# A change to a kernel

A Trainium2 kernel in raw Bass for eight cores. Each change is traced through the code before it is run; then its result is given, and at the end why.

## The inputs

The reference program's inputs, by name, type and shape, before any split over the cores:

~~~text
L0_attn_hidden_states: float32 [4, 4096, 1024]
L0_attn_Wqkv_kernel: float32 [1024, 3072]
L0_attn_Wqkv_bias: float32 [3072]
L0_attn_Wo_kernel: float32 [1024, 1024]
L0_attn_Wo_bias: float32 [1024]
L0_attn_rope_cache: float32 [256, 32, 2]
L0_ffn_W_r: float32 [1024, 1024]
L0_ffn_W_k: float32 [1024, 1024]
L0_ffn_W_v: float32 [1024, 1024]
L0_ffn_mu_r: float32 [1024]
L0_ffn_mu_k: float32 [1024]
~~~

## The kernel

This version passes the check below. Parts that the changes do not touch are left out, as marked.

~~~python
import numpy as np
import ml_dtypes
import concourse.bass as bass
import concourse.mybir as mybir
from concourse.bass_utils import run_bass_kernel_spmd
from contextlib import ExitStack
F32 = mybir.dt.float32
F16 = mybir.dt.float16
BF16 = mybir.dt.bfloat16
AF = mybir.ActivationFunctionType
ALU = mybir.AluOpType
AX = mybir.AxisListType
AP = bass.AP
NH, HD, DM = 16, 64, 1024
NT = 18
FIRST, LAST = 2, 17
GROUPS = {1: [[0, 1], [2, 3, 4, 5], [6, 7, 8, 9], [10, 11, 12, 13], [14, 15, 16, 17]],
          3: [[2, 3], [4, 5, 6, 7], [8, 9, 10, 11], [12, 13, 14, 15], [16, 17]]}
BLOCKS = {1: ["k0", "r0", "k1", "v0", "r1", "v1", "k2", "r2", "v2", "k3", "r3", "v3", "k4", "r4", "v4"],
          3: ["k0", "r0", "v0", "k1", "r1", "v1", "k2", "r2", "v2", "k3", "r3", "v3", "k4", "r4", "v4"]}
PAIRS = {st: [(g, tl[2 * i:2 * i + 2], 256 * i) for g, tl in enumerate(GROUPS[st]) for i in range(len(tl) // 2)]
         for st in GROUPS}
PAIRS_TO = {st: [sum(1 for p in PAIRS[st] if p[0] <= g) for g in range(len(GROUPS[st]))] for st in GROUPS}
XPAR = {1: 0, 3: 1}
def units_of_ffn():
    order, kind_no = {}, {}
    for st in GROUPS:
        n, kn = 0, {"k": 0, "r": 0, "v": 0}
        for b in BLOCKS[st]:
            kind, g = b[0], int(b[1:])
            subs = range(8) if kind == "k" else [(i, js) for i in range(len(GROUPS[st][g])) for js in range(2)]
            for s in subs:
                order[st, kind, g, s] = n
                kind_no[st, kind, g, s] = kn[kind]
                n += 1
                kn[kind] += 1
        for kind in "krv":
            kind_no[st, kind, "all"] = kn[kind]
    return order, kind_no
UN, UK = units_of_ffn()
ORDER_KIND = {st: [None] * sum(1 for key in UN if key[0] == st) for st in GROUPS}
for _key, _n in UN.items():
    ORDER_KIND[_key[0]][_n] = (_key[1], UK[_key])
LN_LIST = [(1, t) for t in range(NT)] + [(2, t) for t in range(8)] + [(2, "H")] + [(2, t) for t in range(8, NT)]
LN_LIST += [(3, t) for t in range(FIRST, LAST + 1)]
LN = {key: n for n, key in enumerate(LN_LIST)}
PE_TRANSPOSED = 6
def tp_of(key):
    n = LN[key]
    if n < PE_TRANSPOSED:
        return "tev", n + 1
    return f"tp{n % 2}", 16 * ((n - PE_TRANSPOSED) // 2 + 1)
def slot(ph, t):
    return t % 8 if ph == 1 else (t + 2) % 8
def slot_counts(plan):
    count, at = [0] * 8, {}
    for ph, t in plan:
        count[slot(ph, t)] += 16
        at[ph, t] = count[slot(ph, t)]
    return at
BY_POOL = [(2, t) for t in range(NT)] + [(3, t) for t in range(FIRST, FIRST + 8)]
LD = slot_counts([(1, t) for t in range(NT)] + [(3, t) for t in range(FIRST + 8, LAST + 1)])
LD.update(slot_counts(BY_POOL))
STO = slot_counts([(1, t) for t in range(NT)] + [(3, t) for t in range(FIRST, LAST + 1)])
STO.update(slot_counts([(2, t) for t in range(FIRST, LAST + 1)]))
def ld_sem(ph, t):
    return f"{'ldg' if (ph, t) in BY_POOL else 'ld'}{slot(ph, t)}"
def sto_sem(ph, t):
    return f"{'stg' if ph == 2 else 'sto'}{slot(ph, t)}"
STEPS = 22
# ... lines 71 to 96 left out
def kv_slot(t):
    return 5 if t == 1 else t % 5
def window(i):
    return [0, 1, 2] if i == 1 else [i - 1, i, i + 1 if i < LAST else 1]
SLOT_R, SLOT_K, SLOT_V, SLOT_Q2, SLOT_K2 = 0, 1, 2, 3, 4
SLOT_V2, SLOT_O2 = SLOT_K, SLOT_R
SLOTS = {1: dict(k=SLOT_K, r=SLOT_R, v=SLOT_V), 3: dict(k=SLOT_K2, r=SLOT_Q2, v=SLOT_V)}
def build_nc():
    nc = bass.Bass("TRN2", target_bir_lowering=False)
    dt = nc.dram_tensor
    x0_d = dt("x0", [NT * 128, DM], F32, kind="ExternalInput").ap()
    wqkv_d = dt("wqkv", [DM, 3 * DM], F32, kind="ExternalInput").ap()
    wqkvb_d = dt("wqkvb", [1, 3 * DM], F32, kind="ExternalInput").ap()
    bvt_d = dt("bvt", [128, 8], F32, kind="ExternalInput").ap()
    wo_d = dt("wo", [DM, DM], F32, kind="ExternalInput").ap()
    wob_d = dt("wob", [1, DM], F32, kind="ExternalInput").ap()
    wr_d = dt("wr", [DM, DM], F32, kind="ExternalInput").ap()
    wk_d = dt("wk", [DM, DM], F32, kind="ExternalInput").ap()
    wv_d = dt("wv", [DM, DM], F32, kind="ExternalInput").ap()
    mu_d = dt("mu", [128, 16], F32, kind="ExternalInput").ap()
    cs_d = dt("cs", [128, 2, 3, 64], F32, kind="ExternalInput").ap()
    ident_d = dt("identx", [128, 128], F16, kind="ExternalInput").ap()
    gates_d = dt("gates", [128, 3, 256], BF16, kind="ExternalInput").ap()
    bsel_d = dt("bsel", [128, 1], F32, kind="ExternalInput").ap()
    out_d = dt("out", [16 * 128, DM], F32, kind="ExternalOutput").ap()
    xscr = dt("xscr", [NT * 128, DM], F32).ap()
    nscr = dt("nscr", [NT + 1, 256], F32).ap()
    st = ExitStack()
    sb = lambda n, s, d: st.enter_context(nc.sbuf_tensor(n, s, d))
    xs_sb = sb("xs_sb", [128, 8, DM], F32)
    w_sb = sb("w_sb", [128, 5, 8, DM], F16)
    ln_tm = sb("ln_tm", [128, 2, DM], F16)
    ident = sb("ident", [128, 128], F16)
    row0 = sb("row0", [128, 128], F16)
    gates_sb = sb("gates_sb", [128, 3, 256], BF16)
    mu_sb = sb("mu_sb", [128, 16], F32)
    negmu = sb("negmu", [128, 16], F32)
    bsel_sb = sb("bsel_sb", [128, 1], F32)
    bns = sb("bns", [128, 2, 12], F32)
    mv = sb("mv", [128, 4, 4], F32)
    consts = sb("consts", [128, 2], F32)
    hcol = sb("hcol", [128, 8], F16)
    knq = sb("knq", [128, NT + 1, 2], F32)
    nall = sb("nall", [128, 128, 2], F32)
    kq = sb("kq", [128, NT + 1, 2], F32)
    cb = sb("cb", [128, NT], F32)
    cbt = sb("cbt", [128, 2], F32)
    nrm = sb("nrm", [128, NH], F32)
    zs = sb("zs", [128, 2, 4], F32)
    rt = sb("rt", [128, 2, 3, 64], F16)
    ffn, att = {}, {}
    FFN_TILES = [("lnf", [128, 2, 8, 272], F16), ("d_fm", [128, 8, 256], F16),
                 ("xk1", [128, 8, 512], F16), ("xr1", [128, 8, 512], F16),
                 ("kf1", [128, 8, 512], F16), ("xk0", [128, 8, 512], F16), ("xr0", [128, 8, 512], F16),
                 ("kf0", [128, 8, 512], F16), ("th", [128, 4, DM], F32), ("t_sb", [128, 2, 512], F32)]
    ATT_TILES = [("ln2fm", [128, 2, 8, 128], F16), ("k_tm", [128, DM], F16), ("q_tm", [128, DM], F16),
                 ("krot", [128, DM], F16), ("qrot", [128, 2 * DM], F16), ("t1", [128, DM], F16),
# ... lines 154 to 159 left out
    with ExitStack() as s1:
        for n, s, d in FFN_TILES:
            ffn[n] = s1.enter_context(nc.sbuf_tensor(n, s, d))
    with ExitStack() as s2:
        for n, s, d in ATT_TILES:
            att[n] = s2.enter_context(nc.sbuf_tensor(n, s, d))
    pj = st.enter_context(nc.psum_tensor("pj", [128, 2, 512], F32))
    pv = st.enter_context(nc.psum_tensor("pv", [128, 2, 512], F32))
    sc = st.enter_context(nc.psum_tensor("sc", [128, 2, 1024], F32))
    def bank(st_, n):
        b = (n + (2 if st_ == 3 else 0)) % 8
        if b < 2:
            return pj[:, b, :]
        if b < 4:
            return pv[:, b - 2, :]
        return sc[:, (b - 4) // 2, 512 * (b % 2):512 * (b % 2) + 512]
    names = ["cst", "idn", "wk0", "wk1", "wr0", "wr1", "wv", "wq", "wka", "wva", "wo", "w3k", "w3r", "gb", "gc", "tpe", "tev",
             "tp0", "tp1", "stt", "rs", "ap", "dve", "pl", "pre", "hc"]
    names += [f"{n}{i}" for n in ("ld", "sto", "ldg", "stg") for i in range(8)]
    for stg in (1, 3):
        names += [f"{n}_{stg}" for n in ("pc", "mxk", "mxr", "mk", "mr", "mv", "ek", "er", "sq", "ev", "rd")]
    names += ["mu", "ea", "eo", "kb", "qb", "rk", "rq", "sqk", "sqq", "one", "kn", "qn", "nw", "nr", "kq", "cb", "zero",
              "tk", "tq", "ta", "score", "exp", "gate", "pvd", "nm"]
    S = {n: st.enter_context(nc.semaphore(n)) for n in names}
    xtile = lambda ph, t: xs_sb[:, slot(ph, t), :]
    xkb = [ffn["xk0"], ffn["xk1"]]
    xrb = [ffn["xr0"], ffn["xr1"]]
    kfb = [ffn["kf0"], ffn["kf1"]]
    lnf, d_fm, th, t_sb = ffn["lnf"], ffn["d_fm"], ffn["th"], ffn["t_sb"]
    def gpsimd_program(g):
        own = [0]
        def step(inst):
            own[0] += 1
            return inst.then_inc(S["pl"], 1)
        def weights(sl, src, cols, sem, lo=0, n=DM):
            g.dma_start(w_sb[:, sl, :, lo:lo + n],
                        AP(src.tensor, cols + lo, [[src.shape[1], 128], [128 * src.shape[1], 8], [1, n]])
                        ).then_inc(S[sem], 16)
        def rstd(n):
            s = n % 4
            g.wait_ge(S["stt"], n + 1)
            step(g.tensor_scalar(mv[:, s, 2:3], mv[:, s, 1:2], 1e-5, None, ALU.add))
            g.wait_ge(S["pl"], own[0])
            g.tensor_tensor(mv[:, s, 3:4], mv[:, s, 2:3], consts[:, 0:1], ALU.pow).then_inc(S["rs"], 1)
        def chunk(sl, src, cols, c, sem):
            g.dma_start(w_sb[:, sl, c, :], AP(src.tensor, c * 128 * src.shape[1] + cols, [[src.shape[1], 128], [1, DM]])
                        ).then_inc(S[sem], 16)
        def load(ph, t):
            src = xscr[t * 128:(t + 1) * 128, :]
            g.dma_start(xtile(ph, t), src).then_inc(S[ld_sem(ph, t)], 16)
        g.wait_ge(S["ld0"], 16)
        g.wait_ge(S["ld1"], 16)
        weights(SLOT_K, wk_d, 0, "wk0", 0, 512)
        g.wait_ge(S["pre"], 1)
        for n in range(2):
            rstd(n)
        weights(SLOT_K, wk_d, 0, "wk1", 512, 512)
        weights(SLOT_R, wr_d, 0, "wr0", 0, 512)
        weights(SLOT_R, wr_d, 0, "wr1", 512, 512)
        for n in range(2, 4):
            rstd(n)
        weights(SLOT_V, wv_d, 0, "wv")
        for n in range(4, 6):
            rstd(n)
        done = 0
        for gr in (2, 3, 4):
            for t in GROUPS[1][gr]:
                rstd(LN[1, t])
            g.wait_ge(S["pc_1"], PAIRS_TO[1][gr])
            upto = {2: 5, 3: 10, 4: 16}[gr]
            for c in range(done, upto):
                if c < 8:
                    chunk(SLOT_K2, wqkv_d, DM, c, "wka")
                else:
                    chunk(SLOT_Q2, wqkv_d, 0, c - 8, "wq")
            done = upto
        for t in range(4):
            g.wait_ge(S[sto_sem(1, t + 10)], STO[1, t + 10])
            g.wait_ge(S[sto_sem(1, t)], STO[1, t])
            load(2, t)
        for t in range(2):
            rstd(LN[2, t])
        g.wait_ge(S["mxr_1"], len(PAIRS[1]))
        g.dma_start(att["bqk"][:, :], AP(wqkvb_d.tensor, 0, [[0, 128], [1, 2 * DM]])).then_inc(S["gb"], 16)
        g.wait_ge(S["mk_1"], UK[1, "k", "all"])
        weights(SLOT_V2, wqkv_d, 2 * DM, "wva")
        g.wait_ge(S["mr_1"], UK[1, "r", "all"])
        g.wait_ge(S["rd_1"], UK[1, "v", "all"])
        g.dma_start(att["bo_in"][:, :], wob_d).then_inc(S["gc"], 16)
        g.dma_start(att["bvt_sb"][:, :], bvt_d).then_inc(S["gc"], 16)
        for t in range(4, 8):
            g.wait_ge(S[sto_sem(1, t + 10)], STO[1, t + 10])
            g.wait_ge(S[sto_sem(1, t)], STO[1, t])
            load(2, t)
        def stabiliser(i):
            a, b, c = window(i)
            g.wait_ge(S["kq"], i + 2)
            step(g.tensor_scalar(cbt[:, 0:1], kq[:, a, 0:1], kq[:, b, 0:1], kq[:, c, 0:1], ALU.max, ALU.max))
            g.wait_ge(S["pl"], own[0])
            step(g.tensor_tensor(cbt[:, 1:2], cbt[:, 0:1], kq[:, i + 1, 1:2], ALU.mult))
            g.wait_ge(S["pl"], own[0])
            step(g.tensor_tensor(cbt[:, 0:1], cbt[:, 1:2], consts[:, 1:2], ALU.pow))
            g.wait_ge(S["pl"], own[0])
            g.tensor_scalar(cb[:, i:i + 1], cbt[:, 0:1], -0.125, None, ALU.mult).then_inc(S["cb"], 1)
        def w3_chunk(c):
            if c < 8:
                chunk(SLOT_K2, wk_d, 0, c, "w3k")
            else:
                chunk(SLOT_Q2, wr_d, 0, c - 8, "w3r")
        for t in range(STEPS):
            if t >= 1 and t + 1 < NT:
                rstd(LN[2, t + 1])
            if FIRST <= t - 5 <= LAST:
                j = t - 5
                g.wait_ge(S["eo"], EO[t - 1, "o", 1])
                g.dma_start(xscr[j * 128:(j + 1) * 128, :], xtile(2, j)).then_inc(S[sto_sem(2, j)], 16)
            if t < 4:
                for c in (2 * t, 2 * t + 1):
                    chunk(SLOT_O2, wo_d, 0, c, "wo")
            if t == 4:
                g.wait_ge(S["ap"], LN[2, 0] + 1)
                load(2, 8)
            if t == 18:
# ... lines 283 to 296 left out
            if t == 6:
                rstd(LN[2, "H"])
                g.wait_ge(S["ap"], LN[2, "H"] + 1)
                load(2, 9)
            if t == LAST:
# ... lines 302 to 311 left out
        g.wait_ge(S["eo"], EO[21, "o", 1])
        g.dma_start(xscr[LAST * 128:(LAST + 1) * 128, :], xtile(2, LAST)).then_inc(S[sto_sem(2, LAST)], 16)
        g.wait_ge(S[sto_sem(2, LAST)], STO[2, LAST])
        g.wait_ge(S[sto_sem(2, 9)], STO[2, 9])
        load(3, 9)
        for u in range(6, LAST + 1):
            rstd(LN[3, u])
        for sn in ("wk0", "wk1", "wr0", "wr1", "wv", "wva"):
            g.wait_ge(S[sn], 16)
        for sn in ("wq", "wka", "wo", "w3k", "w3r"):
            g.wait_ge(S[sn], 128)
    def sync_program(y):
        def load(ph, t):
            src = x0_d if ph == 1 else xscr
            y.dma_start(xtile(ph, t), src[t * 128:(t + 1) * 128, :]).then_inc(S[ld_sem(ph, t)], 16)
        def ffn_transpose(stg, t):
            p = next(i for i, pr in enumerate(PAIRS[stg]) if t in pr[1])
            o = 16 + 128 * PAIRS[stg][p][1].index(t)
            y.wait_ge(S["ap"], LN[stg, t] + 1)
            if p >= 2:
                y.wait_ge(S[f"mxr_{stg}"], p - 1)
                y.wait_ge(S[f"pc_{stg}"], p)
            y.dma_start(lnf[:, p % 2, :, o:o + 128], ln_tm[:, LN[stg, t] % 2, :], transpose=True
                        ).then_inc(S[tp_of((stg, t))[0]], 16)
        def ffn_store(stg, t):
            g = next(i for i, tl in enumerate(GROUPS[stg]) if t in tl)
            y.wait_ge(S[f"rd_{stg}"], UK[stg, "v", g, (GROUPS[stg][g].index(t), 1)] + 1)
            dst = xscr[t * 128:(t + 1) * 128, :] if stg == 1 else out_d[(t - FIRST) * 128:(t - FIRST + 1) * 128, :]
            y.dma_start(dst, xtile(stg, t)).then_inc(S[sto_sem(stg, t)], 16)
        def load_after_store(ph, t):
            y.wait_ge(S[sto_sem(ph, t - 8)], STO[ph, t - 8])
            if ph == 3:
                y.wait_ge(S[sto_sem(2, t)], STO[2, t])
            load(ph, t)
        def ffn_sync(stg):
            for g in range(len(GROUPS[stg])):
                for t in GROUPS[stg][g]:
                    ffn_store(stg, t)
                for t in GROUPS[stg][g]:
                    if t + 8 <= LAST:
                        load_after_store(stg, t + 8)
                if g + 2 < len(GROUPS[stg]):
                    for t in GROUPS[stg][g + 2]:
                        ffn_transpose(stg, t)
                if stg == 1 and g == 3:
                    for t in range(2):
                        y.wait_ge(S["ap"], LN[2, t] + 1)
                        if t == 0:
                            y.wait_ge(S["mxr_1"], len(PAIRS[1]))
                        y.dma_start(att["ln2fm"][:, t % 2, :, :], ln_tm[:, LN[2, t] % 2, :], transpose=True
                                    ).then_inc(S[tp_of((2, t))[0]], 16)
        ffn_sync(1)
        for t in range(STEPS):
            if 1 <= t <= NT + 1:
                y.wait_ge(S["nw"], 16 * t)
                if t >= 2:
                    y.wait_ge(S["kq"], t - 1)
                y.dma_start(nall[:, :, :], AP(nscr.tensor, 256 * (t - 1), [[0, 128], [2, 128], [1, 2]])
                            ).then_inc(S["nr"], 16)
            if t >= 1 and t + 1 < NT:
                y.wait_ge(S["ap"], LN[2, t + 1] + 1)
                y.wait_ge(S["mu"], U2[t - 1, "v", 1] + 1)
                y.dma_start(att["ln2fm"][:, (t + 1) % 2, :, :], ln_tm[:, LN[2, t + 1] % 2, :], transpose=True
                            ).then_inc(S[tp_of((2, t + 1))[0]], 16)
            if 1 <= t - 4 <= LAST:
# ... lines 377 to 400 left out
            if t == 6:
                y.wait_ge(S["ap"], LN[2, "H"] + 1)
                y.dma_start(att["hfm"][:, :, :], ln_tm[:, LN[2, "H"] % 2, :], transpose=True
                            ).then_inc(S[tp_of((2, "H"))[0]], 16)
            if t in (18, 19):
# ... lines 406 to 412 left out
            ffn_transpose(3, t)
        ffn_sync(3)
        for t in range(LAST - 7, LAST + 1):
            y.wait_ge(S[sto_sem(3, t)], STO[3, t])
    def transposed(a, t):
        p = t // 2
        a.wait_ge(S["tpe"], t + 1)
        if p == 2:
            a.wait_ge(S["mxr_1"], 1)
            a.wait_ge(S["pc_1"], 2)
        a.activation(lnf[:, p % 2, :, 16 + 128 * (t % 2):144 + 128 * (t % 2)],
                     sc[:, t % 2, :].rearrange("p (c n) -> p c n", c=8), AF.Copy).then_inc(S["tev"], 1)
    def ffn_act(a, stg):
        for b in BLOCKS[stg]:
            kind, g = b[0], int(b[1:])
            n = 128 * len(GROUPS[stg][g])
            if stg == 1 and b == "k0":
                for t in range(4):
                    transposed(a, t)
            if stg == 1 and b == "r0":
                for t in range(4, PE_TRANSPOSED):
                    transposed(a, t)
            if kind == "k":
                kf = kfb[g % 2]
                for j in range(8):
                    u = UK[stg, "k", g, j]
                    a.wait_ge(S[f"mk_{stg}"], u + 1)
                    if j == 0 and g >= 2:
                        m = len(GROUPS[stg][g - 2]) - 1
                        a.wait_ge(S[f"mv_{stg}"], UK[stg, "v", g - 2, (m, 1)] + 1)
                    a.activation(kf[:, j, 0:n], bank(stg, UN[stg, "k", g, j])[:, 0:n], AF.Relu
                                 ).then_inc(S[f"ek_{stg}"], 1)
                    if j >= 2 and j % 2 == 0:
                        a.wait_ge(S[f"ek_{stg}"], u)
                        a.activation(kf[:, j - 2:j, 0:n], kf[:, j - 2:j, 0:n], AF.Square
                                     ).then_inc(S[f"sq_{stg}"], 1)
                a.wait_ge(S[f"ek_{stg}"], UK[stg, "k", g, 7] + 1)
                a.activation(kf[:, 6:8, 0:n], kf[:, 6:8, 0:n], AF.Square).then_inc(S[f"sq_{stg}"], 1)
            elif kind == "r":
                for i in range(len(GROUPS[stg][g])):
                    for js in range(2):
                        a.wait_ge(S[f"mr_{stg}"], UK[stg, "r", g, (i, js)] + 1)
                        if g >= 1 and i == 0 and js == 0:
                            m = len(GROUPS[stg][g - 1]) - 1
                            a.wait_ge(S[f"ev_{stg}"], UK[stg, "v", g - 1, (m, 1)] + 1)
                        a.activation(th[:, i, 512 * js:512 * (js + 1)], bank(stg, UN[stg, "r", g, (i, js)]),
                                     AF.Tanh, scale=0.5).then_inc(S[f"er_{stg}"], 1)
    def scalar_program(a):
        def load(t):
            a.dma_start(xtile(1, t), x0_d[t * 128:(t + 1) * 128, :]).then_inc(S[ld_sem(1, t)], 16)
        load(0)
        load(1)
        a.dma_start(ident[:, :], ident_d).then_inc(S["idn"], 16)
        load(2)
        load(3)
        for o, i in ((mu_sb[:, :], mu_d), (bsel_sb[:, :], bsel_d), (gates_sb[:, :, :], gates_d)):
            a.dma_start(o, i).then_inc(S["cst"], 16)
        a.dma_start(t_sb[:, 0, 0:384], cs_d.rearrange("p a b d -> p (a b d)")).then_inc(S["cst"], 16)
        for t in range(4, 8):
            load(t)
        ffn_act(a, 1)
        for t in range(STEPS):
            i = t - 3
            for n in range(8):
                if 1 <= i <= LAST:
                    p = 8 * (i - 1) + n
                    a.wait_ge(S["score"], p + 1)
                    if n == 0:
                        a.wait_ge(S["cb"], i)
                    if p >= 4:
                        a.wait_ge(S["pvd"], p - 3)
                    a.activation(att["probs"][:, p % 4, :], sc[:, p % 2, 0:768], AF.Exp,
                                 bias=cb[:, i:i + 1], scale=0.125).then_inc(S["exp"], 1)
                un = units_of_step(t)
                u = un[n] if n < len(un) else None
                if u is not None and u[0] in "kqv":
                    name, js = u
                    key = (t, name, js)
                    src = pj[:, U2[key] % 2, :]
                    a.wait_ge(S["mu"], U2[key] + 1)
                    if name == "k":
                        if t >= 1:
                            a.wait_ge(S["rk"], t)
                            a.wait_ge(S["sqk"], t)
                        dst = att["k_tm"][:, 512 * js:512 * (js + 1)]
                    elif name == "q":
                        if t >= 2:
                            a.wait_ge(S["rq"], t - 1)
                            a.wait_ge(S["sqq"], t - 1)
                        dst = att["q_tm"][:, 512 * js:512 * (js + 1)]
                    else:
                        if t == 0:
                            a.wait_ge(S["zero"], 1)
                        if t >= 5:
                            a.wait_ge(S["pvd"], 8 * (t - 4))
                        dst = AP(att["vaug"], kv_slot(t) * NH * 65 + 65 * 8 * js, [[6 * NH * 65, 128], [65, 8], [1, 64]])
                    a.activation(dst, src, AF.Copy).then_inc(S["ea"], 1)
                if n == 3 and t < NT:
                    a.wait_ge(S["kb"], t + 1)
                    if t >= 2:
                        a.wait_ge(S["qn"], t - 1)
                    a.activation(att["sqn"][:, :], att["k_tm"][:, :], AF.Square).then_inc(S["sqk"], 1)
                if n == 5 and 1 <= t < NT:
                    a.wait_ge(S["qb"], t)
                    a.wait_ge(S["kn"], t + 1)
                    a.activation(att["sqn"][:, :], att["q_tm"][:, :], AF.Square).then_inc(S["sqq"], 1)
        ffn_act(a, 3)
    own = [0]
    def step(inst):
        own[0] += 1
        return inst.then_inc(S["dve"], 1)
    def stats(v, key):
        n = LN[key]
        ph, t = key
        if t == "H":
            v.wait_ge(S["eo"], EO[5, "o", 1])
            x = xtile(2, 1)
        else:
            v.wait_ge(S[ld_sem(ph, t)], LD[ph, t])
            x = xtile(ph, t)
        for h in range(2):
            step(v.bn_stats(bns[:, n % 2, 6 * h:6 * h + 6], x[:, 512 * h:512 * (h + 1)]))
        v.wait_ge(S["dve"], own[0])
        v.bn_aggr(mv[:, n % 4, 0:2], bns[:, n % 2, :]).then_inc(S["stt"], 1)
    def apply(v, key):
        n = LN[key]
        x = xtile(2, 1) if key[1] == "H" else xtile(*key)
        v.wait_ge(S["rs"], n + 1)
        if n >= 2:
            sem, val = tp_of(LN_LIST[n - 2])
            v.wait_ge(S[sem], val)
        v.tensor_scalar(ln_tm[:, n % 2, :], x, mv[:, n % 4, 0:1], mv[:, n % 4, 3:4], ALU.subtract, ALU.mult
                        ).then_inc(S["ap"], 1)
    def mix_delta(v, stg, p):
        g, tl, o = PAIRS[stg][p]
        b = p % 2
        col = AP(lnf, b * 8 * 272 + 15, [[2 * 8 * 272, 128], [272, 8], [1, 1]])
        end = AP(lnf, (1 - b) * 8 * 272 + 271, [[2 * 8 * 272, 128], [272, 8], [1, 1]])
        for t in tl:
            sem, val = tp_of((stg, t))
            v.wait_ge(S[sem], val)
        if stg == 1 and p == 0:
            v.memset(col, 0.0).then_inc(S["pc_1"], 1)
        elif stg == 3 and p == 0:
            v.wait_ge(S["hc"], 1)
            v.tensor_copy(col, AP(hcol, 0, [[8, 128], [1, 8], [1, 1]])).then_inc(S["pc_3"], 1)
        elif tl[0] == FIRST:
            v.wait_ge(S["cst"], 64)
            v.tensor_scalar(col, end, bsel_sb[:, 0:1], None, ALU.mult).then_inc(S[f"pc_{stg}"], 1)
        else:
            v.tensor_copy(col, end).then_inc(S[f"pc_{stg}"], 1)
        v.wait_ge(S[f"pc_{stg}"], p + 1)
        step(v.tensor_tensor(d_fm[:, :, :], lnf[:, b, :, 16:272], lnf[:, b, :, 15:271], ALU.subtract))
    def mix_part(v, stg, p, which, lo, hi):
        g, tl, o = PAIRS[stg][p]
        b = p % 2
        dst = (xkb if which == "k" else xrb)[(g + XPAR[stg]) % 2]
        moff = 8 if which == "k" else 0
        if lo == 0:
            v.wait_ge(S["dve"], own[0])
            if g >= 2:
                last = 7 if which == "k" else (len(GROUPS[stg][g - 2]) - 1, 1)
                v.wait_ge(S[f"m{which}_{stg}"], UK[stg, which, g - 2, last] + 1)
        for c in range(lo, hi):
            inst = v.scalar_tensor_tensor(dst[:, c, o:o + 256], d_fm[:, c, :], negmu[:, moff + c:moff + c + 1],
                                          lnf[:, b, c, 16:272], ALU.mult, ALU.add)
        if hi == 8:
            inst.then_inc(S[f"mx{which}_{stg}"], 1)
    def mix(v, stg, p):
        mix_delta(v, stg, p)
        mix_part(v, stg, p, "k", 0, 8)
        mix_part(v, stg, p, "r", 0, 8)
    def norm_pair(v, stg, a, b):
        stats(v, (stg, a))
        stats(v, (stg, b))
        apply(v, (stg, a))
        apply(v, (stg, b))
    def v_block(v, stg, g):
        n = len(GROUPS[stg][g])
        def residual(i, js):
            u = UK[stg, "v", g, (i, js)]
            x = xtile(stg, GROUPS[stg][g][i])[:, 512 * js:512 * (js + 1)]
            v.wait_ge(S[f"ev_{stg}"], u + 1)
            v.scalar_tensor_tensor(x, t_sb[:, u % 2, :], 0.25, x, ALU.mult, ALU.add).then_inc(S[f"rd_{stg}"], 1)
        before = None
        for i in range(n):
            for js in range(2):
                u = UK[stg, "v", g, (i, js)]
                v.wait_ge(S[f"er_{stg}"], UK[stg, "r", g, (i, js)] + 1)
                v.wait_ge(S[f"mv_{stg}"], u + 1)
                if u >= 2:
                    v.wait_ge(S[f"rd_{stg}"], u - 1)
                v.scalar_tensor_tensor(t_sb[:, u % 2, :], th[:, i, 512 * js:512 * (js + 1)], 1.0,
                                       bank(stg, UN[stg, "v", g, (i, js)]), ALU.add, ALU.mult
                                       ).then_inc(S[f"ev_{stg}"], 1)
                if before is not None:
                    residual(*before)
                before = (i, js)
        residual(*before)
    def ffn_groups(v, stg):
        G = GROUPS[stg]
        for g in range(len(G)):
            v_block(v, stg, g)
            if g + 2 < len(G):
                tl = G[g + 2]
                for i in range(0, len(tl), 2):
                    norm_pair(v, stg, tl[i], tl[i + 1])
                for i in range(len(tl) // 2):
                    mix(v, stg, PAIRS_TO[stg][g + 1] + i)
            if stg == 1 and g == 3:
                norm_pair(v, 2, 0, 1)
    def vector_program(v):
        v.memset(consts[:, 0:1], -0.5)
        v.memset(knq[:, :, :], 0.0)
        v.memset(row0[:, :], 0.0).then_inc(S["one"], 1)
        v.wait_ge(S["one"], 1)
        v.memset(row0[0:1, :], 1.0)
        v.memset(consts[:, 1:2], 0.5).then_inc(S["pre"], 1)
        norm_pair(v, 1, 0, 1)
        norm_pair(v, 1, 2, 3)
        v.wait_ge(S["cst"], 64)
        step(v.tensor_scalar(negmu[:, :], mu_sb[:, :], 1.0, None, ALU.subtract))
        v.tensor_copy(rt[:, 0, :, :], AP(t_sb, 0, [[1024, 128], [64, 3], [1, 64]]))
        v.tensor_scalar(rt[:, 1, :, 0:32], AP(t_sb, 192, [[1024, 128], [64, 3], [1, 32]]), -1.0, None, ALU.mult)
        step(v.tensor_copy(rt[:, 1, :, 32:64], AP(t_sb, 224, [[1024, 128], [64, 3], [1, 32]])))
        mix(v, 1, 0)
        norm_pair(v, 1, 4, 5)
        mix(v, 1, 1)
        mix(v, 1, 2)
        ffn_groups(v, 1)
        v.wait_ge(S["mr_1"], UK[1, "r", "all"])
        v.wait_ge(S["mk_1"], UK[1, "k", "all"])
        v.memset(att["qrot"][:, :], 0.0)
        v.memset(att["bo16"][:, :], 0.0)
        v.memset(AP(att["vaug"], 64, [[6 * NH * 65, 128], [65, 6 * NH], [1, 1]]), 1.0).then_inc(S["zero"], 1)
        def gate(i, n):
            p = 8 * (i - 1) + n
            gi = 1 if i == FIRST else (2 if i == LAST else 0)
            edge = AP(att["probs"], (p % 4) * 768, [[4 * 768, 128], [512, 2], [128, 2], [1, 128]])
            msk = AP(gates_sb, gi * 256, [[768, 128], [128, 2], [0, 2], [1, 128]])
            v.wait_ge(S["exp"], p + 1)
            v.tensor_tensor(edge, edge, msk, ALU.mult).then_inc(S["gate"], 1)
        def norm(i, r):
            q = 4 * (i - 1) + r
            src = lambda off, w: AP(pv, (q % 2) * 512 + off, [[1024, 128], [65, 4], [1, w]])
            v.wait_ge(S["pvd"], 8 * (i - 1) + 2 * r + 2)
            step(v.tensor_scalar(zs[:, 0, :], src(64, 1), 1e-30, None, ALU.max))
            v.wait_ge(S["dve"], own[0])
            step(v.reciprocal(zs[:, 1, :], zs[:, 0, :]))
            v.wait_ge(S["dve"], own[0])
            if r == 0 and i >= 3:
                v.wait_ge(S["ta"], 16 * (i - 2))
            v.tensor_tensor(AP(att["attn_tm"], (i % 2) * DM + 256 * r, [[2 * DM, 128], [64, 4], [1, 64]]), src(0, 64),
                            AP(zs, 4, [[8, 128], [1, 4], [0, 64]]), ALU.mult).then_inc(S["nm"], 1)
        heads = lambda tl, off: AP(tl, off, [[DM, 128], [128, 8], [64, 2], [1, 64]])
        swapped = lambda tl: AP(tl, 32, [[DM, 128], [64, 16], [-32, 2], [1, 32]])
        halves = lambda tl: AP(tl, 0, [[DM, 128], [64, 16], [32, 2], [1, 32]])
        def rope_products(t, src):
            par = 2 if t == 1 else t % 2
            step(v.tensor_tensor(heads(att["t1"], 0), heads(src, 0),
                                 AP(rt, par * 64, [[384, 128], [0, 8], [0, 2], [1, 64]]), ALU.mult))
            step(v.tensor_tensor(halves(att["t2"]), swapped(src),
                                 AP(rt, 192 + par * 64, [[384, 128], [0, 16], [32, 2], [1, 32]]), ALU.mult))
        def k_bias(t):
            v.wait_ge(S["ea"], EA[t, "k", 1])
            if t == 0:
                v.wait_ge(S["gb"], 16)
            v.tensor_tensor(att["k_tm"][:, :], att["k_tm"][:, :], att["bqk"][:, DM:2 * DM], ALU.add
                            ).then_inc(S["kb"], 1)
        def k_rope_a(t):
            v.wait_ge(S["kb"], t + 1)
            rope_products(t, att["k_tm"])
        def k_rope_b(t):
            v.wait_ge(S["dve"], own[0])
            if t >= 1:
                v.wait_ge(S["tk"], 16 * t)
            v.tensor_tensor(att["krot"][:, :], att["t1"][:, :], att["t2"][:, :], ALU.add).then_inc(S["rk"], 1)
        def q_bias(t):
            v.wait_ge(S["ea"], EA[t, "q", 1])
            v.tensor_tensor(att["q_tm"][:, :], att["q_tm"][:, :], att["bqk"][:, 0:DM], ALU.add
                            ).then_inc(S["qb"], 1)
        def q_rope_a(t):
            v.wait_ge(S["qb"], t)
            rope_products(t, att["q_tm"])
        def q_rope_b(t):
            v.wait_ge(S["dve"], own[0])
            if t >= 2:
                v.wait_ge(S["tq"], 16 * (t - 1))
            v.tensor_tensor(AP(att["qrot"], 0, [[2 * DM, 128], [256, 8], [192, 2], [1, 64]]),
                            heads(att["t1"], 0), heads(att["t2"], 0), ALU.add).then_inc(S["rq"], 1)
        def max_norm(src, dst, sem, ready, val):
            v.wait_ge(S[ready], val)
            step(v.tensor_reduce(nrm[:, :], src[:, :].rearrange("p (h d) -> p h d", h=NH), AX.X, ALU.add))
            v.wait_ge(S["dve"], own[0])
            v.tensor_reduce(dst, nrm[:, :], AX.X, ALU.max).then_inc(S[sem], 1)
        def spread_norms(t):
            v.wait_ge(S["nr"], 16 * (t + 1))
            v.tensor_reduce(kq[:, t, :], nall[:, :, :].rearrange("p k b -> p b k"), AX.X, ALU.max
                            ).then_inc(S["kq"], 1)
        def out_half(t, js):
            h = slice(512 * js, 512 * (js + 1))
            if t == 4:
                v.wait_ge(S["gc"], 32)
                v.wait_ge(S["mu"], U2[t, "b", js] + 1)
                v.tensor_tensor(att["bo16"][0:1, h], pj[0:1, U2[t, "b", js] % 2, :], att["bo_in"][:, h], ALU.add
                                ).then_inc(S["eo"], 1)
            elif 1 <= t - 4 <= LAST:
                x = xtile(2, t - 4)[:, h]
                v.wait_ge(S["mu"], U2[t, "o", js] + 1)
                v.tensor_tensor(x, pj[:, U2[t, "o", js] % 2, :], x, ALU.add).then_inc(S["eo"], 1)
        def attended(i):
            return 1 <= i <= LAST
        for t in range(STEPS):
# ... lines 726 to 795 left out
            if t == 6:
                stats(v, (2, "H"))
                apply(v, (2, "H"))
            if t == 7:
                sem, val = tp_of((2, "H"))
                v.wait_ge(S[sem], val)
                v.tensor_scalar(AP(hcol, 0, [[8, 128], [1, 8], [1, 1]]),
                                AP(att["hfm"], 127, [[8 * 128, 128], [128, 8], [1, 1]]),
                                bsel_sb[:, 0:1], None, ALU.mult).then_inc(S["hc"], 1)
        out_half(21, 1)
        mix_part(v, 3, 1, "k", 0, 8)
        norm_pair(v, 3, 6, 7)
        mix_part(v, 3, 1, "r", 0, 8)
        mix(v, 3, 2)
        ffn_groups(v, 3)
    def transpose(t, i):
        t.wait_ge(S["ap"], i + 1)
        if i == 0:
            t.wait_ge(S["idn"], 16)
        if i >= 2:
            t.wait_ge(S["tev"], i - 1)
        for c in range(8):
            last = t.matmul(sc[:, i % 2, 128 * c:128 * (c + 1)], ln_tm[:, i % 2, 128 * c:128 * (c + 1)], ident[:, :],
                            start=True, stop=True)
        last.then_inc(S["tpe"], 1)
    def ffn_pe(t, stg):
        W = SLOTS[stg]
        for b in BLOCKS[stg]:
            kind, g = b[0], int(b[1:])
            tl = GROUPS[stg][g]
            n = 128 * len(tl)
            xp = (g + XPAR[stg]) % 2
            subs = range(8) if kind == "k" else [(i, js) for i in range(len(tl)) for js in range(2)]
            if stg == 1 and b == "k0":
                for i in range(4):
                    transpose(t, i)
            if stg == 1 and b == "r0":
                t.wait_ge(S["ek_1"], 8)
                for i in range(4, PE_TRANSPOSED):
                    transpose(t, i)
            for s in subs:
                u = UN[stg, kind, g, s]
                first = s in (0, (0, 0))
                if kind == "k" and first:
                    t.wait_ge(S[f"mxk_{stg}"], PAIRS_TO[stg][g])
                if kind == "r" and first:
                    t.wait_ge(S[f"mxr_{stg}"], PAIRS_TO[stg][g])
                if kind == "v" and first:
                    t.wait_ge(S[f"sq_{stg}"], 4 * (g + 1))
                if g == 0 and stg == 1 and kind == "k" and s in (0, 4):
                    t.wait_ge(S["wk0" if s == 0 else "wk1"], 16)
                if g == 0 and stg == 1 and kind == "r" and s in ((0, 0), (0, 1)):
                    t.wait_ge(S["wr0" if s == (0, 0) else "wr1"], 16)
                if g == 0 and stg == 1 and kind == "v" and first:
                    t.wait_ge(S["wv"], 16)
                if g == 0 and stg == 3 and kind in "kr" and first:
                    t.wait_ge(S["w3k" if kind == "k" else "w3r"], 128)
                if stg == 1 and 4 <= u < 8:
                    t.wait_ge(S["tev"], 4)
                if stg == 1 and 12 <= u < 16:
                    t.wait_ge(S["tev"], PE_TRANSPOSED)
                if u >= 8:
                    kind8, no8 = ORDER_KIND[stg][u - 8]
                    t.wait_ge(S[f"e{kind8}_{stg}"], no8 + 1)
                elif stg == 3:
                    t.wait_ge(S["exp"], 8 * LAST)
                    t.wait_ge(S["nm"], 4 * LAST)
                    if u >= 6:
                        t.wait_ge(S["eo"], EO[21, "o", u - 6])
                ps = bank(stg, u)
                for c in range(8):
                    if kind == "k":
                        last = t.matmul(ps[:, 0:n], w_sb[:, W["k"], c, 128 * s:128 * (s + 1)], xkb[xp][:, c, 0:n],
                                        start=(c == 0), stop=(c == 7))
                    else:
                        i, js = s
                        src = xrb[xp] if kind == "r" else kfb[g % 2]
                        last = t.matmul(ps, src[:, c, 128 * i:128 * (i + 1)],
                                        w_sb[:, W[kind], c, 512 * js:512 * (js + 1)],
                                        start=(c == 0), stop=(c == 7))
                last.then_inc(S[f"m{kind}_{stg}"], 1)
    def tensor_program(t):
        ffn_pe(t, 1)
        def scores(i, n):
            p = 8 * (i - 1) + n
            if n == 0:
                t.wait_ge(S["tk"], 16 * min(i + 2, NT))
                t.wait_ge(S["tq"], 16 * i)
            if p >= 2:
                t.wait_ge(S["exp"], p - 1)
            for ci, w in enumerate(window(i)):
                last = t.matmul(sc[:, p % 2, 256 * ci:256 * (ci + 1)], att["kT"][:, kv_slot(w), n, :],
                                att["qT"][:, i % 4, 2 * n:2 * n + 2, :], start=True, stop=True)
            last.then_inc(S["score"], 1)
# ... lines 890 to 905 left out
        def unit(s, name, js):
# ... lines 907 to 922 left out
            if u < 2:
                t.wait_ge(S["ev_1"], UK[1, "v", "all"])
            elif U2_LIST[u - 2][1] in "bo":
                t.wait_ge(S["eo"], EO[U2_LIST[u - 2]])
# ... lines 927 to 957 left out
        def _(t):
            tensor_program(t)
        @block.vector
        def _(v):
            vector_program(v)
        @block.scalar
        def _(a):
            scalar_program(a)
        @block.gpsimd
        def _(g):
            gpsimd_program(g)
        @block.sync
        def _(y):
            sync_program(y)
# ... lines 972 to 982 left out
    wv = np.ascontiguousarray(inputs["L0_ffn_W_v"], dtype=np.float32).T.copy()
# ... lines 984 to 1001 left out
    for core in range(8):
# ... lines 1003 to 1021 left out
_NC_CACHE = None
def kernel(**inputs):
    global _NC_CACHE
    in_maps = host_prep(inputs)
    if _NC_CACHE is None:
        _NC_CACHE = build_nc()
    res = run_bass_kernel_spmd(_NC_CACHE, in_maps, core_ids=list(range(8)))
    out = np.empty((4, 4096, DM), np.float32)
    for core in range(8):
        b, h = core // 2, core % 2
        out[b, h * 2048:(h + 1) * 2048] = res.results[core]["out"]
    return out
~~~

## The check

Each version is built for the chip and then run in the instruction-level simulator with its race detector on. The run must end, and the outputs must be finite and agree with the reference within bounds. A version can fail by a data race, a semaphore race, a deadlock, NaN or inf, wrong values, a read of memory that it has not written, or a refusal by the build. The simulator fills memory that was never written with NaN and refuses most reads of bytes that still belong to an earlier tile. The race detector takes semaphore waits and drains, with what follows from them, as order. Queue order serves between TensorE's matmuls and transposes, except in the row-tile case below; on another engine it does not order a compute instruction's write after an earlier compute instruction's read, whatever the distance. It also counts as data races, when nothing orders them, two engines on one PSUM bank and 32-partition quadrant, reads included; two matmuls from different row tiles of one tiling mode into one bank and quadrant; and two Pool instructions in which different Q7 cores both read or both write the same 16 partitions, the cores being counted from each operand's start partition. A wait on an engine's compute instruction covers its earlier compute instructions. Most reads of SBUF or PSUM bytes last written under another tensor's name are refused, padding included.

## Change 1, to the kernel above

~~~diff
--- before.py
+++ after.py
@@ -16,19 +16,27 @@
 FIRST, LAST = 2, 17
 GROUPS = {1: [[0, 1], [2, 3, 4, 5], [6, 7, 8, 9], [10, 11, 12, 13], [14, 15, 16, 17]],
           3: [[2, 3], [4, 5, 6, 7], [8, 9, 10, 11], [12, 13, 14, 15], [16, 17]]}
-BLOCKS = {1: ["k0", "r0", "k1", "v0", "r1", "v1", "k2", "r2", "v2", "k3", "r3", "v3", "k4", "r4", "v4"],
+BLOCKS = {1: ["k0", "k1", "r0", "r1a", "v0", "r1b", "v1", "k2", "r2", "v2", "k3", "r3", "v3", "k4", "r4", "v4"],
           3: ["k0", "r0", "v0", "k1", "r1", "v1", "k2", "r2", "v2", "k3", "r3", "v3", "k4", "r4", "v4"]}
 PAIRS = {st: [(g, tl[2 * i:2 * i + 2], 256 * i) for g, tl in enumerate(GROUPS[st]) for i in range(len(tl) // 2)]
          for st in GROUPS}
 PAIRS_TO = {st: [sum(1 for p in PAIRS[st] if p[0] <= g) for g in range(len(GROUPS[st]))] for st in GROUPS}
 XPAR = {1: 0, 3: 1}
+def block_of(stg, b):
+    kind, g = b[0], int(b[1])
+    n = len(GROUPS[stg][g])
+    if kind == "k":
+        return kind, g, list(range(8))
+    lo, hi = {"": (0, n), "a": (0, n // 2), "b": (n // 2, n)}[b[2:]]
+    return kind, g, [(i, js) for i in range(lo, hi) for js in range(2)]
+def th_slot(stg, g, i):
+    return (i + 2) % 4 if stg == 1 and g == 1 else i
 def units_of_ffn():
     order, kind_no = {}, {}
     for st in GROUPS:
         n, kn = 0, {"k": 0, "r": 0, "v": 0}
         for b in BLOCKS[st]:
-            kind, g = b[0], int(b[1:])
-            subs = range(8) if kind == "k" else [(i, js) for i in range(len(GROUPS[st][g])) for js in range(2)]
+            kind, g, subs = block_of(st, b)
             for s in subs:
                 order[st, kind, g, s] = n
                 kind_no[st, kind, g, s] = kn[kind]
@@ -132,8 +140,9 @@
     mu_sb = sb("mu_sb", [128, 16], F32)
     negmu = sb("negmu", [128, 16], F32)
     bsel_sb = sb("bsel_sb", [128, 1], F32)
+    nmr = sb("nmr", [128, PE_TRANSPOSED], F32)
     bns = sb("bns", [128, 2, 12], F32)
-    mv = sb("mv", [128, 4, 4], F32)
+    mv = sb("mv", [128, 6, 4], F32)
     consts = sb("consts", [128, 2], F32)
     hcol = sb("hcol", [128, 8], F16)
     knq = sb("knq", [128, NT + 1, 2], F32)
@@ -196,11 +205,17 @@
                         AP(src.tensor, cols + lo, [[src.shape[1], 128], [128 * src.shape[1], 8], [1, n]])
                         ).then_inc(S[sem], 16)
         def rstd(n):
-            s = n % 4
+            s = n % 6
             g.wait_ge(S["stt"], n + 1)
             step(g.tensor_scalar(mv[:, s, 2:3], mv[:, s, 1:2], 1e-5, None, ALU.add))
             g.wait_ge(S["pl"], own[0])
-            g.tensor_tensor(mv[:, s, 3:4], mv[:, s, 2:3], consts[:, 0:1], ALU.pow).then_inc(S["rs"], 1)
+            if n < PE_TRANSPOSED:
+                step(g.tensor_tensor(mv[:, s, 3:4], mv[:, s, 2:3], consts[:, 0:1], ALU.pow))
+                g.wait_ge(S["pl"], own[0])
+                g.tensor_scalar(nmr[:, n:n + 1], mv[:, s, 0:1], mv[:, s, 3:4], -1.0, ALU.mult, ALU.mult
+                                ).then_inc(S["rs"], 1)
+            else:
+                g.tensor_tensor(mv[:, s, 3:4], mv[:, s, 2:3], consts[:, 0:1], ALU.pow).then_inc(S["rs"], 1)
         def chunk(sl, src, cols, c, sem):
             g.dma_start(w_sb[:, sl, c, :], AP(src.tensor, c * 128 * src.shape[1] + cols, [[src.shape[1], 128], [1, DM]])
                         ).then_inc(S[sem], 16)
@@ -214,13 +229,13 @@
         for n in range(2):
             rstd(n)
         weights(SLOT_K, wk_d, 0, "wk1", 512, 512)
-        weights(SLOT_R, wr_d, 0, "wr0", 0, 512)
-        weights(SLOT_R, wr_d, 0, "wr1", 512, 512)
         for n in range(2, 4):
             rstd(n)
-        weights(SLOT_V, wv_d, 0, "wv")
+        weights(SLOT_R, wr_d, 0, "wr0", 0, 512)
         for n in range(4, 6):
             rstd(n)
+        weights(SLOT_R, wr_d, 0, "wr1", 512, 512)
+        weights(SLOT_V, wv_d, 0, "wv")
         done = 0
         for gr in (2, 3, 4):
             for t in GROUPS[1][gr]:
@@ -329,7 +344,7 @@
             o = 16 + 128 * PAIRS[stg][p][1].index(t)
             y.wait_ge(S["ap"], LN[stg, t] + 1)
             if p >= 2:
-                y.wait_ge(S[f"mxr_{stg}"], p - 1)
+                y.wait_ge(S[f"mxr_{stg}"], 3 if stg == 1 and p == 3 else p - 1)
                 y.wait_ge(S[f"pc_{stg}"], p)
             y.dma_start(lnf[:, p % 2, :, o:o + 128], ln_tm[:, LN[stg, t] % 2, :], transpose=True
                         ).then_inc(S[tp_of((stg, t))[0]], 16)
@@ -360,6 +375,9 @@
                             y.wait_ge(S["mxr_1"], len(PAIRS[1]))
                         y.dma_start(att["ln2fm"][:, t % 2, :, :], ln_tm[:, LN[2, t] % 2, :], transpose=True
                                     ).then_inc(S[tp_of((2, t))[0]], 16)
+        y.wait_ge(S["wk1"], 16)
+        load(1, 6)
+        load(1, 7)
         ffn_sync(1)
         for t in range(STEPS):
             if 1 <= t <= NT + 1:
@@ -422,14 +440,25 @@
             a.wait_ge(S["pc_1"], 2)
         a.activation(lnf[:, p % 2, :, 16 + 128 * (t % 2):144 + 128 * (t % 2)],
                      sc[:, t % 2, :].rearrange("p (c n) -> p c n", c=8), AF.Copy).then_inc(S["tev"], 1)
+    def apply_early(a, t):
+        a.wait_ge(S["rs"], t + 1)
+        if t >= 2:
+            a.wait_ge(S["tev"], t - 1)
+        a.activation(ln_tm[:, t % 2, :], xtile(1, t), AF.Identity, bias=nmr[:, t:t + 1], scale=mv[:, t % 6, 3:4]
+                     ).then_inc(S["ap"], 1)
     def ffn_act(a, stg):
         for b in BLOCKS[stg]:
-            kind, g = b[0], int(b[1:])
+            kind, g, subs = block_of(stg, b)
             n = 128 * len(GROUPS[stg][g])
             if stg == 1 and b == "k0":
-                for t in range(4):
+                for t in range(0, 4, 2):
+                    apply_early(a, t)
+                    apply_early(a, t + 1)
                     transposed(a, t)
-            if stg == 1 and b == "r0":
+                    transposed(a, t + 1)
+            if stg == 1 and b == "k1":
+                for t in range(4, PE_TRANSPOSED):
+                    apply_early(a, t)
                 for t in range(4, PE_TRANSPOSED):
                     transposed(a, t)
             if kind == "k":
@@ -449,14 +478,14 @@
                 a.wait_ge(S[f"ek_{stg}"], UK[stg, "k", g, 7] + 1)
                 a.activation(kf[:, 6:8, 0:n], kf[:, 6:8, 0:n], AF.Square).then_inc(S[f"sq_{stg}"], 1)
             elif kind == "r":
-                for i in range(len(GROUPS[stg][g])):
-                    for js in range(2):
-                        a.wait_ge(S[f"mr_{stg}"], UK[stg, "r", g, (i, js)] + 1)
-                        if g >= 1 and i == 0 and js == 0:
-                            m = len(GROUPS[stg][g - 1]) - 1
-                            a.wait_ge(S[f"ev_{stg}"], UK[stg, "v", g - 1, (m, 1)] + 1)
-                        a.activation(th[:, i, 512 * js:512 * (js + 1)], bank(stg, UN[stg, "r", g, (i, js)]),
-                                     AF.Tanh, scale=0.5).then_inc(S[f"er_{stg}"], 1)
+                for i, js in subs:
+                    a.wait_ge(S[f"mr_{stg}"], UK[stg, "r", g, (i, js)] + 1)
+                    if g >= 1 and js == 0 and th_slot(stg, g, i) == 0:
+                        m = len(GROUPS[stg][g - 1]) - 1
+                        a.wait_ge(S[f"ev_{stg}"], UK[stg, "v", g - 1, (m, 1)] + 1)
+                    a.activation(th[:, th_slot(stg, g, i), 512 * js:512 * (js + 1)],
+                                 bank(stg, UN[stg, "r", g, (i, js)]), AF.Tanh, scale=0.5
+                                 ).then_inc(S[f"er_{stg}"], 1)
     def scalar_program(a):
         def load(t):
             a.dma_start(xtile(1, t), x0_d[t * 128:(t + 1) * 128, :]).then_inc(S[ld_sem(1, t)], 16)
@@ -468,7 +497,7 @@
         for o, i in ((mu_sb[:, :], mu_d), (bsel_sb[:, :], bsel_d), (gates_sb[:, :, :], gates_d)):
             a.dma_start(o, i).then_inc(S["cst"], 16)
         a.dma_start(t_sb[:, 0, 0:384], cs_d.rearrange("p a b d -> p (a b d)")).then_inc(S["cst"], 16)
-        for t in range(4, 8):
+        for t in range(4, 6):
             load(t)
         ffn_act(a, 1)
         for t in range(STEPS):
@@ -533,7 +562,7 @@
         for h in range(2):
             step(v.bn_stats(bns[:, n % 2, 6 * h:6 * h + 6], x[:, 512 * h:512 * (h + 1)]))
         v.wait_ge(S["dve"], own[0])
-        v.bn_aggr(mv[:, n % 4, 0:2], bns[:, n % 2, :]).then_inc(S["stt"], 1)
+        v.bn_aggr(mv[:, n % 6, 0:2], bns[:, n % 2, :]).then_inc(S["stt"], 1)
     def apply(v, key):
         n = LN[key]
         x = xtile(2, 1) if key[1] == "H" else xtile(*key)
@@ -541,7 +570,7 @@
         if n >= 2:
             sem, val = tp_of(LN_LIST[n - 2])
             v.wait_ge(S[sem], val)
-        v.tensor_scalar(ln_tm[:, n % 2, :], x, mv[:, n % 4, 0:1], mv[:, n % 4, 3:4], ALU.subtract, ALU.mult
+        v.tensor_scalar(ln_tm[:, n % 2, :], x, mv[:, n % 6, 0:1], mv[:, n % 6, 3:4], ALU.subtract, ALU.mult
                         ).then_inc(S["ap"], 1)
     def mix_delta(v, stg, p):
         g, tl, o = PAIRS[stg][p]
@@ -602,7 +631,7 @@
                 v.wait_ge(S[f"mv_{stg}"], u + 1)
                 if u >= 2:
                     v.wait_ge(S[f"rd_{stg}"], u - 1)
-                v.scalar_tensor_tensor(t_sb[:, u % 2, :], th[:, i, 512 * js:512 * (js + 1)], 1.0,
+                v.scalar_tensor_tensor(t_sb[:, u % 2, :], th[:, th_slot(stg, g, i), 512 * js:512 * (js + 1)], 1.0,
                                        bank(stg, UN[stg, "v", g, (i, js)]), ALU.add, ALU.mult
                                        ).then_inc(S[f"ev_{stg}"], 1)
                 if before is not None:
@@ -628,17 +657,24 @@
         v.wait_ge(S["one"], 1)
         v.memset(row0[0:1, :], 1.0)
         v.memset(consts[:, 1:2], 0.5).then_inc(S["pre"], 1)
-        norm_pair(v, 1, 0, 1)
-        norm_pair(v, 1, 2, 3)
+        for t in range(4):
+            stats(v, (1, t))
         v.wait_ge(S["cst"], 64)
         step(v.tensor_scalar(negmu[:, :], mu_sb[:, :], 1.0, None, ALU.subtract))
         v.tensor_copy(rt[:, 0, :, :], AP(t_sb, 0, [[1024, 128], [64, 3], [1, 64]]))
         v.tensor_scalar(rt[:, 1, :, 0:32], AP(t_sb, 192, [[1024, 128], [64, 3], [1, 32]]), -1.0, None, ALU.mult)
         step(v.tensor_copy(rt[:, 1, :, 32:64], AP(t_sb, 224, [[1024, 128], [64, 3], [1, 32]])))
+        stats(v, (1, 4))
+        stats(v, (1, 5))
         mix(v, 1, 0)
-        norm_pair(v, 1, 4, 5)
-        mix(v, 1, 1)
-        mix(v, 1, 2)
+        mix_delta(v, 1, 1)
+        mix_part(v, 1, 1, "k", 0, 8)
+        mix_delta(v, 1, 2)
+        mix_part(v, 1, 2, "k", 0, 8)
+        mix_part(v, 1, 2, "r", 0, 8)
+        v.wait_ge(S["mxr_1"], 2)
+        step(v.tensor_tensor(d_fm[:, :, :], lnf[:, 1, :, 16:272], lnf[:, 1, :, 15:271], ALU.subtract))
+        mix_part(v, 1, 1, "r", 0, 8)
         ffn_groups(v, 1)
         v.wait_ge(S["mr_1"], UK[1, "r", "all"])
         v.wait_ge(S["mk_1"], UK[1, "k", "all"])
@@ -821,15 +857,14 @@
     def ffn_pe(t, stg):
         W = SLOTS[stg]
         for b in BLOCKS[stg]:
-            kind, g = b[0], int(b[1:])
+            kind, g, subs = block_of(stg, b)
             tl = GROUPS[stg][g]
             n = 128 * len(tl)
             xp = (g + XPAR[stg]) % 2
-            subs = range(8) if kind == "k" else [(i, js) for i in range(len(tl)) for js in range(2)]
             if stg == 1 and b == "k0":
                 for i in range(4):
                     transpose(t, i)
-            if stg == 1 and b == "r0":
+            if stg == 1 and b == "k1":
                 t.wait_ge(S["ek_1"], 8)
                 for i in range(4, PE_TRANSPOSED):
                     transpose(t, i)
~~~

### Trace

1. Hunks in order.
- `BLOCKS[1]` now runs k0, k1, r0, r1a, v0, r1b, v1. `block_of` and `th_slot` are new, and the unit numbering (UN, UK) follows from `BLOCKS` and `block_of`.
- `nmr` [128, 6] F32 is added, and `mv` grows from 4 slots to 6.
- Pool `rstd` adds a third operation for n < 6, which writes `nmr`. The place of the wr0, wr1 and wv loads among the `rstd` calls changes.
- Sync waits for mxr_1 >= 3 at pair 3, and now loads tiles 6 and 7.
- ACT `apply_early` writes ln_tm and increments ap. Transposes 4 and 5 move to the k1 block, and Tanh writes th through `th_slot`.
- ACT's last load loop now takes only tiles 4 and 5. DVE uses `n % 6`, and `v_block` reads th through `th_slot`.
- The DVE prologue has six stats and no early apply. The r parts come in the order pair 0, pair 2, pair 1, with `d_fm` computed twice for pair 1.
- PE uses `block_of`, and transposes 4 and 5 come before k1.

2. Units of stage 1: k0 0-7, k1 8-15, r0 16-19, r1a 20-23, v0 24-27, r1b 28-31, v1 32-39, k2 from 40. The bank is u % 8. For u >= 8 the PE waits on the evictor of u-8: r0 (16) on ek of k1 unit 8, v0 (24) on er of r0, r1b (28) on er of r1a, v1 (32) on ev of v0, v1 (36) on er of r1b. `ORDER_KIND` is built from the same walk, so kind and count agree. The er counts are r0 1-4, r1a 5-8 and r1b 9-12, which is also ACT's block order.

3. Do transposes 4 and 5 meet live banks? They write `sc[:, i % 2, :]`, banks 4-5 and 6-7. PE first waits `ek_1 >= 8`, so all of k0 has been read. Transpose 4 waits tev >= 3 and transpose 5 waits tev >= 4. k1 units 8-11 take banks 0-3; units 12-15 take banks 4-7 after `t.wait_ge(S["tev"], PE_TRANSPOSED)`. That condition was written on u, and u 12-15 now are exactly k1's second half. For k0, units 4-7 wait tev 4. No bank is shared by two engines without order.

4. The early apply. ACT: apply 0, apply 1, transposed 0, transposed 1, apply 2 (tev >= 1), apply 3 (tev >= 2), transposed 2 and 3, then k0's Relu and Square, then apply 4 (tev >= 3), apply 5 (tev >= 4), transposed 4 and 5. tev >= t-1 means transposed(t-2) has ended, and that one waited `tpe >= t-1`, so PE has read ln_tm slot t % 2. Can ACT stall before its own transposed? Apply 2 needs only transposed 0, issued earlier. Apply 5 needs tev 4, also issued earlier. No cycle arises.

5. The operands. ACTIVATE computes func(scale * in + bias), as the Trainium skill's "ScalarE: Activation LUTs" says, with [128,1] operands allowed. With scale = `mv[:, t % 6, 3:4]` and bias = nmr = mean * rstd * (-1), the result is (x - mean) * rstd. Pool writes slot 3, waits `pl`, then writes nmr and increments rs; ACT waits rs >= t+1. The x tile is visible through ld -> DVE stats -> stt -> Pool -> rs. Pool touches only SBUF here.

6. ap now has two incrementing engines. Can a wait be met by the wrong one? ACT gives 1-6. DVE's first apply is n = 6, after mix pair 2 has waited tev >= 6, and ACT's transposed 5 follows all six ap increments. PE's waits ap 1-6 precede the tpe increments that tev 6 rests on. So increment 7 follows every earlier increment and every earlier wait. The suspicion of a semaphore race ends there.

7. mv and bns reuse. bn_stats(2) writes bns slot 0 after bn_aggr(0) read it; the `dve` wait inside stats(1) is on later DVE instructions and so covers bn_aggr(0). The same holds for stats 3, 4 and 5. bn_aggr(6) rewrites mv slot 0: Pool's reads are behind rs, and ACT's read is behind tev 6, which DVE holds. rstd(6) writes `mv[:, 0, 2:4]` after stt >= 7, which inherits that order. Later slots recycle after six instead of four, so apply(n-6) is followed by waited DVE steps.

8. The DVE prologue. mix(1,0) needs tev 2: mxk 1, mxr 1, pc 1. mix_delta(1,1) needs tev 4 and sets pc 2. Its copy of `lnf[0]` column 271 precedes ACT's transposed(4), which waits mxr_1 >= 1 and pc_1 >= 2. mix_delta(1,2) needs tev 6. ACT gets there after k0's Relu, which needs mxk 1, wk0, wk1 and tev 4. No cycle forms with DVE, as pc 2 is incremented before DVE waits for tev 6.

9. Is d_fm overwritten under a reader? Delta 2 waits pc >= 3, on a copy issued after pair 1's k part, so those reads have ended. Part r of pair 2 makes mxr 2; `v.wait_ge(S["mxr_1"], 2)` then covers all reads of pair 2's delta. The recomputation reads `lnf[:, 1, :, 15:272]`, whose column 15 was set by mix_delta(1,1). mix_part then waits `dve`, reads the fresh delta and makes mxr 3. For b = 1, both the delta and the added term come from pair 1's buffer, and the offset is 0 in xr1; pair 2's is 256. The values stay right.

10. Who overwrites lnf[1]? Pair 3's DMA transposes. Under the old threshold, 2 would be met before pair 1's r part; the hunk raises it to `3 if stg == 1 and p == 3`. Pair 4 waits p-1 = 3 and pc 4. Column 271 of lnf[0], needed by pair 3, is held by pc 4 as well. Pair 3's column write at 15 follows the recomputation's read through mix_part's `dve` wait. PE r0 waits mxr 1 (pair 0 only); r1a waits 3. r1b has no first flag, yet r1a's wait is on the same queue and already covers both pairs.

11. th slots. r0 writes slots 0 and 1; r1a i = 0, 1 writes slots 2 and 3; r1b i = 2 goes to slot 0 and i = 3 to slot 1. The guard `th_slot(stg, g, i) == 0` fires at r1b (2,0) with ev_1 >= 4, so v0 has read both. At g = 2, i = 0 it waits for v1's last ev. `v_block` reads by the same function. Does r1b deadlock? v0's ev needs er 1-4, mv 1-4 and rd, and ACT has passed er 1-4 by then; PE's v0 needs sq >= 4 and wv. DVE then normalises group 2, waiting mk_1 >= 8 and mr_1 >= 4, both met. v1 needs sq 8 and er r1b, neither depending on a later DVE step.

12. Loads. Sync waits `wk1` 16, then loads tiles 6 and 7 on ld6 and ld7 before ffn_sync. Pool issues wk1 after rstd(0), rstd(1), which need only tiles 0 and 1 and pre. stats(1,6) comes after v_block(0), so it can wait. stats 4 and 5 use ACT's loads, issued before ffn_act. wr0, wr1 and wv are each waited under their own names by PE, and rstd(4), rstd(5) before wr1 need only DVE stats 4 and 5, which wait for no weight.

13. Apply 6 on DVE waits tev 5, and apply 7 waits tev 6. Apply 8 waits tp0 >= 16, from sync's transpose of tile 6, which needs ap 7, mxr 3 and pc 3; all come earlier. Sync's stores of tiles 0 and 1 wait for rd, already produced by v_block(0).

14. Space grows by some 56 bytes. Shared and FFN tensors come to roughly 206,000 bytes of the about 212,800 usable. Part of the ATT list is left out, so that sum cannot be formed. Both sets shift together, so their overlaps are unchanged. Parts of the gpsimd, sync and tensor programs, and `units_of_step`, are also left out; no hunk touches them.

15. Weighing: no fault was found. The riskiest new access is the second use of lnf[1] and d_fm for pair 1's r part, closed by `v.wait_ge(S["mxr_1"], 2)` and by sync's threshold of 3. Next comes the shared ap semaphore, closed by tev 6. The forecast is that the version passes.

Verdict before the run: it passes the check (chance of passing: 90 in 100).

### Result

The version passed the check.

## Why change 1 passed

A near version failed with a data race:

~~~text
RaceCondition: Single-core race (core 0)
WRITE(mv) without proper synchronization with prior op READ(mv) which is Pool instruction #6, but this WRITE is only synchronized with Pool instructions through #4.
Prior Instruction I-8872 :  PL TensorScalarPtr out=[dt.float32@mv_set+2:[[16, 128], [1, 1]]] in=[dt.float32@mv_set+1:[[16, 128], [1, 1]], 0.00001] op0=AluOpType.add reverse0=False op1=AluOpType.bypass reverse1=False apply_transpose=False is_tensor_scalar_addr=False is_scalar_tensor_tensor=False is_tensor_tensor_scan=False negate_second_output=False  update:S[pl]++1
[cut]
~~~

From that version to this one:

~~~diff
--- before.py
+++ after.py
@@ -143,5 +143,5 @@
     nmr = sb("nmr", [128, PE_TRANSPOSED], F32)
     bns = sb("bns", [128, 2, 12], F32)
-    mv = sb("mv", [128, 4, 4], F32)
+    mv = sb("mv", [128, 6, 4], F32)
     consts = sb("consts", [128, 2], F32)
     hcol = sb("hcol", [128, 8], F16)
@@ -206,5 +206,5 @@
                         ).then_inc(S[sem], 16)
         def rstd(n):
-            s = n % 4
+            s = n % 6
             g.wait_ge(S["stt"], n + 1)
             step(g.tensor_scalar(mv[:, s, 2:3], mv[:, s, 1:2], 1e-5, None, ALU.add))
@@ -445,5 +445,5 @@
         if t >= 2:
             a.wait_ge(S["tev"], t - 1)
-        a.activation(ln_tm[:, t % 2, :], xtile(1, t), AF.Identity, bias=nmr[:, t:t + 1], scale=mv[:, t % 4, 3:4]
+        a.activation(ln_tm[:, t % 2, :], xtile(1, t), AF.Identity, bias=nmr[:, t:t + 1], scale=mv[:, t % 6, 3:4]
                      ).then_inc(S["ap"], 1)
     def ffn_act(a, stg):
@@ -563,5 +563,5 @@
             step(v.bn_stats(bns[:, n % 2, 6 * h:6 * h + 6], x[:, 512 * h:512 * (h + 1)]))
         v.wait_ge(S["dve"], own[0])
-        v.bn_aggr(mv[:, n % 4, 0:2], bns[:, n % 2, :]).then_inc(S["stt"], 1)
+        v.bn_aggr(mv[:, n % 6, 0:2], bns[:, n % 2, :]).then_inc(S["stt"], 1)
     def apply(v, key):
         n = LN[key]
@@ -571,5 +571,5 @@
             sem, val = tp_of(LN_LIST[n - 2])
             v.wait_ge(S[sem], val)
-        v.tensor_scalar(ln_tm[:, n % 2, :], x, mv[:, n % 4, 0:1], mv[:, n % 4, 3:4], ALU.subtract, ALU.mult
+        v.tensor_scalar(ln_tm[:, n % 2, :], x, mv[:, n % 6, 0:1], mv[:, n % 6, 3:4], ALU.subtract, ALU.mult
                         ).then_inc(S["ap"], 1)
     def mix_delta(v, stg, p):
~~~

The easiest place to break is `mv`. The prologue issues six `stats` with no DVE `apply` between them, so DVE no longer waits on `rs` there. In the kernel before the change, `norm_pair` did that: `apply` waited `v.wait_ge(S["rs"], n + 1)` before a later `stats` took a slot again.

With `n % 4`, tile 4's `bn_aggr` writes slot 0, which Pool's `rstd(0)` reads at element 1. The message names a Pool read of `mv_set+1` and says that the write is ordered only through Pool #4, not #6. The cut text does not print the writer, but the code leaves only tile 4's `bn_aggr`: no engine but DVE and Pool writes `mv`, and DVE's next write of slot 0, for tile 8, follows `apply` waits on `rs`.

`mv = sb("mv", [128, 6, 4], F32)` with `n % 6` gives the six early tiles their own slots. Slot 0 comes back at n = 6, after DVE has waited `tev` 6 in `mix_delta(v, 1, 2)`. That count follows ACT's six applies, each of which waited `rs`, so Pool's and ACT's accesses have ended. The deciding rule is the check's: semaphore waits and what follows from them are order; the message confirms it.

On a chip. No chip run of this version is shown, and a pass in the simulator leaves that open.

The trace in hindsight. The forecast was right. Step 7 decided it: slot 0 is rewritten by bn_aggr(6), Pool is behind `rs`, ACT behind `tev` 6. It tested the six-slot version and did not spell out that four slots would collide at tile 4. Recounted and found to hold: units 0 to 39 and their banks, the `tev`, `mxr_1`, `pc_1` and `er` counts, `ev_1` 4, growth of 24 + 32 = 56 bytes, and about 206,000 bytes for the FFN side. Step 14 left the ATT total open because its list is partly left out; the pass settles that the build found room. Steps 9 and 10 on `d_fm` and `lnf`, and step 6 on `ap`, agree with the result.

To carry over. When a consumer moves to another engine and its producer runs further ahead, count how many slots are live before the first remaining wait, and find for each reused slot the wait that covers every old reader, the intermediate engine's included.
